# A change to a kernel

A Trainium2 kernel in raw Bass. Each change is traced through the code before it is run; then its result is given, and at the end why.

## The inputs

From the reference program:

~~~python
kernel_name = 'mk_seq_preln_d1_jaxref_r4_45c061'
~~~

The reference program's inputs, by name, type and shape:

~~~text
L0_attn_x: float32 [4, 512, 512]
L0_attn_Wq: float32 [512, 512]
L0_attn_Wk: float32 [512, 512]
L0_attn_Wv: float32 [512, 512]
L0_attn_Wo: float32 [512, 512]
L0_attn_Wg1: float32 [512, 32]
L0_attn_Wg2: float32 [32, 512]
L0_attn_norm_weight: float32 [512]
L0_ffn_gate_W_packed: int32 [4096, 256]
L0_ffn_gate_scales: float32 [4096, 16]
L0_ffn_up_W_packed: int32 [4096, 256]
L0_ffn_up_scales: float32 [4096, 16]
L0_ffn_down_W_packed: int32 [512, 2048]
L0_ffn_down_scales: float32 [512, 128]
~~~

## The kernel

This version passes the check below. Parts that the changes do not touch are left out, as marked.

~~~python
from contextlib import ExitStack
import numpy as np
import concourse.bass as bass
from concourse import mybir
from concourse.alu_op_type import AluOpType as ALU
ACT = mybir.ActivationFunctionType
F32 = mybir.dt.float32
F32R = mybir.dt.float32r
F16 = mybir.dt.float16
I32 = mybir.dt.int32
P = 128
BATCH, SEQ, EMBED = 4, 512, 512
HEADS, HD = 16, 32
MLP = 4096
KT = EMBED // P
CHUNKS = SEQ // P
TILES = BATCH * CHUNKS
QB = 4
BLK = 256
BLOCKS = MLP // BLK
UNITS = 3
PAIRS = 2 * BLOCKS
ROWS = TILES // 2
OPS = 7
# ... lines 25 to 27 left out
LN_EPS, RMS_EPS = 1e-5, 1e-6
RSQRT_SEED = 1597463007.0
GATE, UP, DOWN = range(UNITS)
# ... lines 31 to 33 left out
UNIT_BITS, UNIT_SCALE, UNIT_PARTS = (5, 7, 9), (6, 8, 10), (7, 9, 11)
# ... lines 35 to 54 left out
def build(nc, x, wq, wk, wv, wo, wg1, wg2, norm_w, packed, scales,
          rot, mask, decay_q, decay_k, lam_c, ident, out):
    ctx = ExitStack()
    with ctx:
        def sb(name, shape, dt=F32, scope=ctx):
            return scope.enter_context(nc.sbuf_tensor(name, shape, dt))
        def sem(name):
            return ctx.enter_context(nc.semaphore(name))
# ... lines 63 to 82 left out
        wuh = sb("wuh", [P, 2, OPS, P], F32R)
        wul = sb("wul", [P, 2, OPS, P], F32R)
        wdh = sb("wdh", [P, 2, 512], F32R)
        wdl = sb("wdl", [P, 2, 512], F32R)
        with ExitStack() as att:
            xn = sb("xn", [P, 512], F32, att)
            xth = sb("xth", [P, KT, P], F32R, att)
            sq = sb("sq", [P, 512], F32, att)
            oth = sb("oth", [P, KT, P], F32R, att)
            wo_h = sb("wo_h", [P, KT, 512], F32R, att)
            wo_l = sb("wo_l", [P, KT, 512], F32R, att)
            xg = sb("xg", [P, 512], F32, att)
            tg = sb("tg", [P, 512], F32, att)
            rb = sb("rb", [P, 2, 512], F32, att)
            qa = sb("qa", [P, 2, 512], F32, att)
            xtl = sb("xtl", [P, KT, P], F32R, att)
            kd = sb("kd", [P, 512], F32, att)
            g1s = sb("g1s", [P, KT, 4, HD], F32R, att)
            g2s = sb("g2s", [P, 512], F32R, att)
            g4 = sb("g4", [P, P], F32R, att)
            g4h = sb("g4h", [P, P], F32R, att)
            rotT = sb("rotT", [P, 2, CHUNKS, HD], F32, att)
            qr = sb("qr", [P, 2, 512], F32, att)
            dqT = sb("dqT", [P, KT, P], F32, att)
            qT = sb("qT", [P, KT, P], F32, att)
            kT = sb("kT", [P, KT, P], F32, att)
            maskT = sb("maskT", [P, QB, 512], F32, att)
            vs = sb("vs", [P, 2, 512], F32, att)
            qdT = sb("qdT", [P, KT, P], F32, att)
            st = sb("st", [P, KT, HD], F32, att)
            pr = sb("pr", [P, QB, 512], F32, att)
            otl = sb("otl", [P, KT, P], F32R, att)
            nw = sb("nw", [P, KT], F32, att)
            dkT = sb("dkT", [P, HEADS], F32, att)
            lamT = sb("lamT", [P, KT], F32, att)
            ms = sb("ms", [P, HEADS], F32, att)
            rr = sb("rr", [P, HEADS], F32, att)
            g1_in = pr[:, 1, 0:KT * HD].rearrange("p (k d) -> p k d", k=KT)
            g2_in = pr[:, 0, :]
        hx = [sb(f"hx{n}", [P, 512]) for n in range(4)]
        hh = [sb(f"hh{n}", [P, 512], F32R) for n in range(4)]
        hl = [sb(f"hl{n}", [P, 512], F32R) for n in range(4)]
        cxa = sb("cxa", [P, 512])
        cxb = sb("cxb", [P, 512])
        xoh1 = sb("xoh1", [P, OPS, 2, 512], F32R)
# ... lines 128 to 138 left out
        def x1_group(k):
            return X1_ORDER[k // 4], 2 * (k % 4), min(2, OPS - 2 * (k % 4)), x_stage[k // 4]
        bank = [ctx.enter_context(nc.psum_tensor(f"bank{n}", [P, 512], F32)) for n in range(8)]
        BQ, BK, BS, BV, BO = bank[0], bank[1], bank[2:6], bank[6], bank[7]
        GA, GB, GC = bank[0], bank[1], bank[6]
        UA, UB, UC = bank[2], bank[3], bank[4]
        BY = [bank[5], bank[7]]
        BY_LAST = [bank[n] for n in (5, 7, 0, 1, 6, 3, 5, 7)]
        BX = [bank[n] for n in X1_BANKS]
# ... lines 148 to 166 left out
        s_r1 = sem("s_r1")
        s_r2 = sem("s_r2")
        s_st0 = sem("s_st0")
        xn_done = sem("xn_done")
        xt_ps, xt_hi, xt_lo = sem("xt_ps"), sem("xt_hi"), sem("xt_lo")
        qk_ps, g1_ps, v_ps, gate_ps = sem("qk_ps"), sem("g1_ps"), sem("v_ps"), sem("gate_ps")
        g_hi, g_lo = sem("g_hi"), sem("g_lo")
        qk_silu = sem("qk_silu")
        v_sb, gate_tanh = sem("v_sb"), sem("gate_tanh")
        rope_a, rope_b, rope_c = sem("rope_a"), sem("rope_b"), sem("rope_c")
        kd_done = sem("kd_done")
        qkt_ps, qt_sb, kt_sb, qd_sb = sem("qkt_ps"), sem("qt_sb"), sem("kt_sb"), sem("qd_sb")
        score_ps, prob_sb = sem("score_ps"), sem("prob_sb")
        inter_ps, o_ps, kv_ps = sem("inter_ps"), sem("o_ps"), sem("kv_ps")
        oT_sb, ob_ps = sem("oT_sb"), sem("ob_ps")
        st_scaled, st_done = sem("st_scaled"), sem("st_done")
        xg_done, sq_done, ms_done, on_done = (sem("xg_done"), sem("sq_done"), sem("ms_done"),
                                              sem("on_done"))
        ot_ps, ot_hi, ot_lo, wo_ps = sem("ot_ps"), sem("ot_hi"), sem("ot_lo"), sem("wo_ps")
# ... lines 186 to 190 left out
        x1t_ps, x1t_hi, x1t_lo = sem("x1t_ps"), sem("x1t_hi"), sem("x1t_lo")
# ... lines 192 to 198 left out
        NT = 11
        def batches(eng, body, passage):
            for b in range(BATCH):
                for c in range(CHUNKS - 2 * (b == BATCH - 1)):
                    body(b, c)
            passage()
        def near_end(b, c, ahead):
            return isinstance(b, int) and b * CHUNKS + c + ahead >= TILES
        def at_start(b, c):
            return isinstance(b, int) and b == 0 and c == 0
        def wait(eng, signal, count):
            if not isinstance(count, int) or count > 0:
                eng.wait_ge(signal, count)
        def kvs(b, c):
            return b * (CHUNKS - 1) + c
# ... lines 214 to 218 left out
            def load_x(b):
                sp.dma_start(acc[:, 4 * b:4 * b + 4, :], xv[:, 4 * b:4 * b + 4, :]
                             ).then_inc(s_x[b], 16)
            def load_w(n, slot):
                for h in range(2):
                    sp.dma_start(w_in[:, slot, 1024 * h:1024 * h + 1024]
                                 .rearrange("p (k n) -> p k n", k=2),
                                 w_view[n][:, 2 * h:2 * h + 2, :]).then_inc(s_w[n][h], 16)
# ... lines 227 to 245 left out
            def load_unit(q, u):
                k = q * UNITS + u
                wait(sp, dq_bits, 5 * k)
                sp.dma_start(pk, packed[bass.ds(k, 1), :, :].rearrange("a p w -> p (a w)")
                             ).then_inc(s_pk, 16)
                wait(sp, dq_f, k)
                src = scales[bass.ds(k, 1), :, :].rearrange("a r w -> (a r) w")
                sp.dma_start(sc, src.unsqueeze(1).broadcast_to([8, 16, 512])
                             ).then_inc(s_sc, 16)
# ... lines 255 to 266 left out
        def _(act):
            A = nc.scalar.activation
            act.dma_start(idt[:], ident).then_inc(s_id, 16)
            act.dma_start(g1_in, wg1.rearrange("(k p) n -> p k n", p=P)).then_inc(s_g1, 16)
            def weight_hi(n, slot, h):
                act.wait_ge(s_w[n][h], 16)
                A(w_hi[n][:, 2 * h:2 * h + 2, :],
                  w_in[:, slot, 1024 * h:1024 * h + 1024].rearrange("p (k n) -> p k n", k=2),
                  ACT.Copy).then_inc(s_whi, 1)
            def wo_hi():
                act.wait_ge(s_nw, 16)
                for h in range(2):
                    act.wait_ge(s_w[3][h], 16)
                for k in range(KT):
                    A(w_hi[3][:, k, :], w_in[:, 0, 512 * k:512 * k + 512], ACT.Copy,
                      scale=nw[:, k:k + 1]).then_inc(s_whi, 1)
            def norm1(t, ln):
                act.wait_ge(s_r1, ln)
                act.wait_ge(xt_ps, t)
                A(xn[:], acc[:, bass.ds(t, 1), :].rearrange("p a d -> p (a d)"), ACT.Identity,
                  bias=nm1[:, bass.ds(t, 1)], scale=r1[:, bass.ds(t, 1)]).then_inc(xn_done, 1)
            def xt_hi_(t):
                act.wait_ge(xt_ps, t + 1)
                if t == 1:
                    A(oth[:], BO[:].rearrange("p (k t) -> p k t", k=KT), ACT.Copy
                      ).then_inc(xt_hi, 1)
                    return
                if t == 2:
                    act.wait_ge(v_ps, 1)
                    A(xth[:], BO[:].rearrange("p (k t) -> p k t", k=KT), ACT.Copy
                      ).then_inc(xt_hi, 1)
                    return
                act.wait_ge(v_ps, t)
                A(xth[:], BV[:].rearrange("p (k t) -> p k t", k=KT), ACT.Copy).then_inc(xt_hi, 1)
            def gate_low(t):
                act.wait_ge(g1_ps, t + 1)
                act.wait_ge(gate_ps, t)
                A(g4h[96:128, :], BS[3][96:128, 0:P], ACT.Copy)
                A(g4[0:96, :], BS[3][0:96, 0:P], ACT.Copy).then_inc(g_hi, 1)
            def silu_qk(t):
                act.wait_ge(qk_ps, t + 1)
                if not (isinstance(t, int) and t == 0):
                    act.wait_ge(rope_c, t)
                A(qa[:, 0, :], BQ[:], ACT.Silu)
                A(qa[:, 1, :], BK[:], ACT.Silu).then_inc(qk_silu, 1)
            def v_copy(t, par):
                act.wait_ge(v_ps, t + 1)
                if not (isinstance(t, int) and t < 2):
                    act.wait_ge(o_ps, t - 1)
                A(vs[:, par, :], BV[:], ACT.Copy).then_inc(v_sb, 1)
            def tanh_gate(t):
                act.wait_ge(gate_ps, t + 1)
                act.wait_ge(xg_done, t)
                A(tg[:], BS[3][:], ACT.Tanh, scale=0.5).then_inc(gate_tanh, 1)
            def ot_copy(t):
                act.wait_ge(o_ps, t + 1)
                act.wait_ge(on_done, t)
                A(xg[:], BO[:], ACT.Copy).then_inc(oT_sb, 1)
            def square(t):
                act.wait_ge(xg_done, t + 1)
                act.wait_ge(ot_ps, t)
                A(sq[:], xg[:], ACT.Square).then_inc(sq_done, 1)
            def ot_hi_(t):
                act.wait_ge(ot_ps, t + 1)
                act.wait_ge(wo_ps, t)
                A(oth[:], BO[:].rearrange("p (k t) -> p k t", k=KT), ACT.Copy).then_inc(ot_hi, 1)
            def wide_hi(k, n, dst, piece):
                act.wait_ge(s_sum, 4 * n + 4)
                A(dst[:, piece, :, :], ws[:, piece, :, :], ACT.Copy).then_inc(dq_hi, 1)
            def down_hi(k, piece):
                act.wait_ge(dq_f, k + 1)
                A(wdh[:, piece, :].rearrange("p (s m) -> p s m", s=4), ws[:, piece, 0:4, :],
                  ACT.Copy).then_inc(dq_hi, 1)
            act.wait_ge(s_id, 16)
            A(tg[:, 0:1], idt[:, 0:1], ACT.Silu)
# ... lines 342 to 347 left out
            norm1(1, 1)
            weight_hi(2, 2, 0)
            act.wait_ge(s_g1, 16)
            A(g1s[:], g1_in.unsqueeze(2).broadcast_to([P, KT, 4, HD]), ACT.Copy).then_inc(s_ghi, 1)
            weight_hi(2, 2, 1)
            silu_qk(0)
            xt_hi_(1)
            gate_low(0)
            act.wait_ge(s_g2, 16)
            A(g2s[:], g2_in, ACT.Copy).then_inc(s_ghi, 1)
            v_copy(0, 0)
            tanh_gate(0)
            def x1t_hi_(g):
                i, op, n, _ = x1_group(g)
                p, j = i // 4, i % 4
                act.wait_ge(x1t_ps, g + 1)
                A(xoh[p][:, op:op + n, :, P * j:P * j + P],
                  BX[g][:, 0:2 * n * P].rearrange("p (o a t) -> p o a t", o=n, a=2), ACT.Copy
                  ).then_inc(x1t_hi, 1)
            def qk_copies(t):
                act.wait_ge(qkt_ps, t + 1)
                act.wait_ge(score_ps, QB * t)
                A(qT[:], BS[0][:].rearrange("p (k t) -> p k t", k=KT), ACT.Copy).then_inc(qt_sb, 1)
                A(kT[:], BS[1][:].rearrange("p (k t) -> p k t", k=KT), ACT.Copy).then_inc(kt_sb, 1)
            def tile(b, c):
                t = CHUNKS * b + c
                if not at_start(b, c):
                    tanh_gate(t)
                qk_copies(t)
                if at_start(b, c):
                    norm1(2, 2)
                silu_qk(t + 1)
                gate_low(t + 1)
                if at_start(b, c):
                    xt_hi_(2)
                v_copy(t + 1, (c + 1) % 2)
                if not at_start(b, c):
                    ot_hi_(t - 1)
                    xt_hi_(t + 2)
                if not near_end(b, c, 3) and t != 1:
                    norm1(t + 3, 2 if t == 0 else 3 if t < 5 else 4 if t < 9 else 5)
                if t == 0:
# ... lines 390 to 401 left out
            def copy(dst, src, signal):
                A(dst, src[:], ACT.Copy).then_inc(signal, 1)
            def gelu_of(n, src):
                A(hx[n][:], src[:], ACT.Gelu_apprx_tanh).then_inc(h_gelu[n], 1)
            def high_of(n, pair):
                act.wait_ge(h_prod[n], pair + 1)
                A(hh[n][:], hx[n][:], ACT.Copy).then_inc(h_hi[n], 1)
            def x1(first, last):
                for g in range(first, last + 1):
                    x1t_hi_(g)
            def passage():
                s, t = TILES - 2, TILES - 1
                tanh_gate(s)
                qk_copies(s)
                silu_qk(t)
                gate_low(t)
                ot_hi_(s - 1)
                v_copy(t, t % 2)
                x1(0, 2)
                ot_copy(s)
                x1(3, 5)
                square(s)
# ... lines 424 to 465 left out
            def pair(q, p):
                P_ = 2 * q + p
# ... lines 468 to 522 left out
        def _(dve):
            V = nc.vector
            def newton(steps, v, n, r, base, scale, eps):
                vv, tt = nt_v[:, 0:n], nt_t[:, 0:n]
                k = [0]
                def done(ins):
                    k[0] += 1
                    ins.then_inc(steps, 1)
                    dve.wait_ge(steps, base + k[0])
                done(V.tensor_scalar(vv, v, scale, eps, ALU.mult, ALU.add))
# ... lines 533 to 541 left out
            def stats(first, last):
                for t in range(first, last):
                    V.bn_stats(bst1[:, t, :], acc[:, t, :]).then_inc(s_bn1, 1)
            def stats_r(first, last, turn):
                for t in range(first, last):
                    dve.wait_ge(s_bn1, t + 1)
                    V.bn_aggr(ln1[:, t, :], bst1[:, t, :]).then_inc(s_ln1, 1)
                dve.wait_ge(s_ln1, last)
                rows = slice(first, last)
                newton(s_ntl, ln1[:, rows, 1], last - first, r1[:, rows], NT * turn, 1.0, LN_EPS)
                for t in range(first, last, CHUNKS):
                    rows = slice(t, min(t + CHUNKS, last))
                    V.scalar_tensor_tensor(out=nm1[:, rows], in0=ln1[:, rows, 0], scalar=-1.0,
                                           in1=r1[:, rows], op0=ALU.mult, op1=ALU.mult
                                           ).then_inc(s_r1, 1)
            def weight_lo(n, slot, h):
                dve.wait_ge(s_whi, 2 * n + h + 1)
                V.tensor_tensor(w_lo[n][:, 2 * h:2 * h + 2, :],
                                w_in[:, slot, 1024 * h:1024 * h + 1024]
                                .rearrange("p (k n) -> p k n", k=2),
                                w_hi[n][:, 2 * h:2 * h + 2, :].bitcast(F32),
                                ALU.subtract).then_inc(s_wlo, 1)
            def wo_lo():
                dve.wait_ge(s_nw, 16)
                for k in range(KT):
                    dve.wait_ge(s_whi, 6 + k + 1)
                    V.scalar_tensor_tensor(out=w_lo[3][:, k, :],
                                           in0=w_in[:, 0, 512 * k:512 * k + 512],
                                           scalar=nw[:, k:k + 1], in1=w_hi[3][:, k, :].bitcast(F32),
                                           op0=ALU.mult, op1=ALU.subtract).then_inc(s_wlo, 1)
            def xt_lo_(t):
                dve.wait_ge(xt_hi, t + 1)
                if t == 1:
                    V.tensor_tensor(otl[:], BO[:].rearrange("p (k t) -> p k t", k=KT),
                                    oth[:].bitcast(F32), ALU.subtract).then_inc(xt_lo, 1)
                    return
                if t == 2:
                    V.tensor_tensor(xtl[:], BO[:].rearrange("p (k t) -> p k t", k=KT),
                                    xth[:].bitcast(F32), ALU.subtract).then_inc(xt_lo, 1)
                    return
                V.tensor_tensor(xtl[:], BV[:].rearrange("p (k t) -> p k t", k=KT),
                                xth[:].bitcast(F32), ALU.subtract).then_inc(xt_lo, 1)
            def gate_low(t):
                dve.wait_ge(g_hi, t + 1)
                V.tensor_tensor(g4[96:128, :], BS[3][96:128, 0:P], g4h[96:128, :].bitcast(F32),
                                ALU.subtract).then_inc(g_lo, 1)
            def gated(t):
                dve.wait_ge(ob_ps, t + 1)
                dve.wait_ge(gate_tanh, t + 1)
                dve.wait_ge(on_done, t)
                V.scalar_tensor_tensor(out=xg[:], in0=tg[:], scalar=1.0, in1=BS[2][:],
                                       op0=ALU.add, op1=ALU.mult).then_inc(xg_done, 1)
            def normed(t):
                dve.wait_ge(sq_done, t + 1)
                V.tensor_reduce(ms[:], sq[:].rearrange("p (h d) -> p h d", d=HD),
                                mybir.AxisListType.X, ALU.add).then_inc(ms_done, 1)
                dve.wait_ge(ms_done, t + 1)
                newton(s_nt, ms[:], HEADS, rr[:], NT * t, 1.0 / HD, 4 * RMS_EPS)
                V.tensor_tensor(sq[:].rearrange("p (h d) -> p h d", d=HD),
                                xg[:].rearrange("p (h d) -> p h d", d=HD),
                                rr[:].unsqueeze(2).broadcast_to([P, HEADS, HD]),
                                ALU.mult).then_inc(on_done, 1)
            def ot_lo_(t):
                dve.wait_ge(ot_hi, t + 1)
                V.tensor_tensor(otl[:], BO[:].rearrange("p (k t) -> p k t", k=KT),
                                oth[:].bitcast(F32), ALU.subtract).then_inc(ot_lo, 1)
            def add_x1(t):
                dve.wait_ge(wo_ps, t + 1)
                row = acc[:, bass.ds(t, 1), :].rearrange("p a d -> p (a d)")
                wo = BS[2] if t == TILES - 1 else BS[1] if t >= TILES - 3 else BK
                V.tensor_tensor(row, row, wo[:], ALU.add).then_inc(x1_done, 1)
                dve.wait_ge(x1_done, t + 1)
                V.bn_stats(bst1[:, bass.ds(t, 1), :].rearrange("p a d -> p (a d)"), row
                           ).then_inc(bst_done, 1)
# ... lines 616 to 631 left out
            def unit_scale(k):
                dve.wait_ge(dq_bits, 5 * k + 5)
                dve.wait_ge(s_sc, 16 * k + 16)
                wait(dve, dq_lo, 2 * k)
                V.scalar_tensor_tensor(out=ws[:, :, 0:4, :].rearrange("p a s m -> p a (s m)"),
                                       in0=nib.bitcast(F16).rearrange("p (w a) -> p a w", a=2),
                                       scalar=16384.0,
                                       in1=sc.unsqueeze(1).broadcast_to([P, 2, 512]),
                                       op0=ALU.mult, op1=ALU.mult).then_inc(dq_f, 1)
            def stats2(n):
                first, last = LN2_ROWS[n], LN2_ROWS[n + 1]
                rows = slice(first, last)
                dve.wait_ge(bst_done, last)
                for t in range(first, last):
                    V.bn_aggr(ln2[:, t, :], bst1[:, t, :]).then_inc(ln2_done, 1)
                dve.wait_ge(ln2_done, last)
                newton(s_ntl, ln2[:, rows, 1], last - first, r2[:, rows], NT * (4 + n), 1.0,
                       LN_EPS)
                V.scalar_tensor_tensor(out=nm2[:, rows], in0=ln2[:, rows, 0], scalar=-1.0,
                                       in1=r2[:, rows], op0=ALU.mult, op1=ALU.mult
                                       ).then_inc(s_r2, 1)
            def rope_of(b, c, t, ct):
                flat = "p a (h d) -> p (a h) d"
                dve.wait_ge(qk_silu, t + 1)
                dve.wait_ge(qkt_ps, t)
                if b is not None:
                    dve.wait_ge(kd_done, kvs(b, min(c + 1, CHUNKS - 1)))
                V.tensor_tensor(qr[:].rearrange(flat, d=HD), qa[:].rearrange(flat, d=HD),
                                rotT[:, 0, ct, :].unsqueeze(1).broadcast_to([P, 2 * HEADS, HD]),
                                ALU.mult).then_inc(rope_a, 1)
# ... lines 662 to 670 left out
            weight_lo(2, 2, 0)
            dve.wait_ge(s_ghi, 1)
            V.tensor_tensor(g1s[:, :, 2, :], g1_in, g1s[:, :, 2, :].bitcast(F32),
                            ALU.subtract).then_inc(s_glo, 1)
            weight_lo(2, 2, 1)
            dve.wait_ge(s_rot, 16)
            rope_of(None, 0, 0, 0)
            xt_lo_(1)
            gate_low(0)
            dve.wait_ge(s_x[0], 16)
            stats(2, 4)
            dve.wait_ge(s_ghi, 2)
            V.tensor_tensor(g2s[32:64, :], g2_in[32:64, :], g2s[32:64, :].bitcast(F32),
                            ALU.subtract).then_inc(s_glo, 1)
            stats_r(2, 4, 1)
            dve.wait_ge(s_x[1], 16)
            stats(4, 8)
            dve.wait_ge(s_tab, 16 * 4)
            def decayed_q(t):
                dve.wait_ge(qt_sb, t + 1)
                dve.wait_ge(o_ps, t)
                V.tensor_tensor(qdT[:], BS[0][:].rearrange("p (k t) -> p k t", k=KT), dqT[:],
                                ALU.mult).then_inc(qd_sb, 1)
            def masked(t):
                for r in range(QB):
                    dve.wait_ge(score_ps, QB * t + r + 1)
                    V.tensor_tensor(pr[:, r, :], BS[r][:], maskT[:, r, :],
                                    ALU.mult).then_inc(prob_sb, 1)
            def state(b, c, src):
                dve.wait_ge(kv_ps, kvs(b, c) + 1)
                if c:
                    dve.wait_ge(st_scaled, b * (CHUNKS - 2) + c)
                else:
                    dve.wait_ge(inter_ps, b * (CHUNKS - 1))
                kv = src[:, 0:KT * HD].rearrange("p (g d) -> p g d", g=KT)
                if c:
                    V.tensor_tensor(st[:], st[:], kv, ALU.add).then_inc(st_done, 1)
                else:
                    V.tensor_copy(st[:], kv).then_inc(st_done, 1)
            def x1t_lo_(g):
                i, op, n, _ = x1_group(g)
                p, j = i // 4, i % 4
                dve.wait_ge(x1t_hi, g + 1)
                if g == 2:
                    dve.wait_ge(x1t_ps, 4)
                if g == 19:
                    dve.wait_ge(wo_ps, TILES)
                part = (slice(None), slice(op, op + n), slice(None), slice(P * j, P * j + P))
                V.tensor_tensor(xol[p][part],
                                BX[g][:, 0:2 * n * P].rearrange("p (o a t) -> p o a t", o=n, a=2),
                                xoh[p][part].bitcast(F32), ALU.subtract).then_inc(x1t_lo, 1)
            def tile(b, c):
                t = CHUNKS * b + c
                if not at_start(b, c):
                    normed(t - 1)
                decayed_q(t)
                gate_low(t + 1)
                if at_start(b, c):
                    xt_lo_(2)
                rope_of(b, c, t + 1, (c + 1) % CHUNKS)
                if not at_start(b, c):
                    ot_lo_(t - 1)
                masked(t)
                if not at_start(b, c):
                    xt_lo_(t + 2)
                    add_x1(t - 1)
# ... lines 737 to 759 left out
            def add_y(pair, rows, j):
                dve.wait_ge(y_ps, ROWS * pair + j + 1)
                row = acc[:, ROWS * rows + j, :]
                V.tensor_tensor(row, row, BY[j % 2][:], ALU.add).then_inc(y_add, 1)
            def add_y_last(j):
                dve.wait_ge(y_ps, ROWS * (PAIRS - 1) + j + 1)
                row = acc[:, ROWS + j, :]
                V.tensor_tensor(row, row, BY_LAST[j][:], ALU.add).then_inc(y_add, 1)
            def total(dst, a, b, signal):
                V.tensor_tensor(dst, a[:], b, ALU.add).then_inc(signal, 1)
            def prod(n, src, pair):
                dve.wait_ge(h_gelu[n], pair + 1)
                V.tensor_tensor(hx[n][:], hx[n][:], src[:], ALU.mult).then_inc(h_prod[n], 1)
            def low_of(n, pair):
                dve.wait_ge(h_hi[n], pair + 1)
                V.tensor_tensor(hl[n][:], hx[n][:], hh[n][:].bitcast(F32), ALU.subtract
                                ).then_inc(h_lo[n], 1)
            def up_22(pair):
                dve.wait_ge(u_copy, 3 * pair + 3)
                dve.wait_ge(u_ps, 7 * pair + 5)
                total(cxa[:], UC, cxa[:], u_sum)
                dve.wait_ge(u_sum, 3 * pair + 2)
                prod(C22, cxa, pair)
            def up_21(pair):
                dve.wait_ge(u_ps, 7 * pair + 6)
                prod(C21, UA, pair)
            def up_12(pair):
                dve.wait_ge(u_ps, 7 * pair + 7)
                total(UC[:], UC, cxb[:], u_sum)
            def x1(first, last):
                for g in range(first, last + 1):
                    x1t_lo_(g)
            def passage():
                s, t = TILES - 2, TILES - 1
                normed(s - 1)
                decayed_q(s)
                gate_low(t)
                ot_lo_(s - 1)
                rope_of(BATCH - 1, s % CHUNKS, t, t % CHUNKS)
                masked(s)
                x1(0, 3)
                gated(s)
                x1(4, 5)
# ... lines 803 to 845 left out
            def pair(q, p):
                P_ = 2 * q + p
                ready = isinstance(q, int) and q == 0
                last = isinstance(q, int) and q == BLOCKS - 1
                def y(j):
                    add_y(P_ - 1, 1 - p, j)
# ... lines 852 to 922 left out
            def decay_k_(b, c, t):
                pool.wait_ge(rope_c, t + 1)
                pool.wait_ge(kv_ps, kvs(b, c))
                nc.gpsimd.tensor_tensor(kd[:].rearrange("p (h d) -> p h d", d=HD),
                                        qr[:, 1, :].rearrange("p (h d) -> p h d", d=HD),
                                        dkT[:].unsqueeze(2).broadcast_to([P, HEADS, HD]),
                                        ALU.mult).then_inc(kd_done, 1)
            def scaled(b, c):
                pool.wait_ge(inter_ps, kvs(b, c))
                pool.wait_ge(st_done, kvs(b, c))
                nc.gpsimd.tensor_tensor(st[:], st[:], lamT[:].unsqueeze(2)
                                        .broadcast_to([P, KT, HD]), ALU.mult
                                        ).then_inc(st_scaled, 1)
            def part(op):
                return ws[:, :, op, :]
# ... lines 938 to 950 left out
            def wide_lo(k, hi, lo, pieces=(0, 1)):
                for piece in pieces:
                    pool.wait_ge(dq_hi, 2 * k + piece + 1)
                    nc.gpsimd.tensor_tensor(lo[:, piece, :, :], ws[:, piece, :, :],
                                            hi[:, piece, :, :].bitcast(F32), ALU.subtract
                                            ).then_inc(dq_lo, 1)
            def down_lo(k, pieces=(0, 1)):
                for piece in pieces:
                    pool.wait_ge(dq_hi, 2 * k + piece + 1)
                    nc.gpsimd.tensor_tensor(wdl[:, piece, :].rearrange("p (s m) -> p s m", s=4),
                                            ws[:, piece, 0:4, :],
                                            wdh[:, piece, :].bitcast(F32)
                                            .rearrange("p (s m) -> p s m", s=4), ALU.subtract
                                            ).then_inc(dq_lo, 1)
# ... lines 965 to 972 left out
                def x(op):
                    return src[:, 256 * op:256 * op + 256]
                def half(t, h):
                    return acc[:, t, 256 * h:256 * h + 256].rearrange("p (m n) -> p n m", n=2)
# ... lines 977 to 993 left out
            def unit_lo(t, piece):
                if t == UNIT_PARTS[GATE]:
                    wide_lo(GATE, wgh, wgl, (piece,))
                if t == UNIT_PARTS[UP]:
                    wide_lo(UP, wuh, wul, (piece,))
                if t == UNIT_PARTS[DOWN]:
                    down_lo(DOWN, (piece,))
# ... lines 1001 to 1015 left out
            def passage():
                rope_b_(TILES - 1, CHUNKS - 1)
                scaled(BATCH - 1, CHUNKS - 2)
                for n in range(2, 8):
                    x1_sums(n)
            batches(pool, tile, passage)
            def pair(q, p):
                ready = isinstance(q, int) and q == 0
                last = isinstance(q, int) and q == BLOCKS - 1
                if p == 1 and not ready:
                    down_lo(3 * q + DOWN)
                if p == 1 and not last:
                    unit_sums(3 * q + 3 + GATE, 2 * q + 2 + GATE)
                    wide_lo(3 * q + 3 + GATE, wgh, wgl)
                if p == 0 and not ready:
                    unit_sums(3 * q + UP, 2 * q + UP)
                    wide_lo(3 * q + UP, wuh, wul)
            blocks(pool, pair)
        @block.tensor
        def _(pe):
            def split3(dst, ws, xs, start, stop):
                (w_h, w_l), (x_h, x_l) = ws, xs
                pe.matmul(dst, w_h, x_h, start=start, stop=False)
                pe.matmul(dst, w_h, x_l, start=False, stop=False)
                return pe.matmul(dst, w_l, x_h, start=False, stop=stop)
            def project(dst, n, halves=None, x=(xth, xtl)):
                for k in range(KT):
                    if halves and k in (0, 2):
                        pe.wait_ge(halves[0], halves[1] + k // 2)
                    ins = split3(dst[:], (x[0][:, k, :], x[1][:, k, :]),
                                 (w_hi[n][:, k, :], w_lo[n][:, k, :]), k == 0, k == KT - 1)
                return ins
            def transposes(dst, src):
                for k in range(KT):
                    ins = pe.transpose(dst[:, P * k:P * k + P], src[:, P * k:P * k + P], idt[:])
                return ins
            def x_transpose(t):
                pe.wait_ge(xn_done, t + 1)
                if isinstance(t, int) and t == 1:
                    transposes(BO, xn).then_inc(xt_ps, 1)
                    return
                if isinstance(t, int) and t == 2:
                    pe.wait_ge(xt_lo, 2)
                    transposes(BO, xn).then_inc(xt_ps, 1)
                    return
                pe.wait_ge(v_sb, t)
                transposes(BV, xn).then_inc(xt_ps, 1)
            def qk_transpose(t):
                pe.wait_ge(rope_c, t + 1)
                transposes(BS[0], qr[:, 0, :])
                transposes(BS[1], qr[:, 1, :]).then_inc(qkt_ps, 1)
            def q_ready(t):
                pe.wait_ge(xt_hi, t + 1)
                pe.wait_ge(xt_lo, t + 1)
                pe.wait_ge(qk_silu, t)
            def q_part(k, x=(xth, xtl)):
                split3(BQ[:], (x[0][:, k, :], x[1][:, k, :]), (w_hi[0][:, k, :], w_lo[0][:, k, :]),
                       k == 0, k == KT - 1)
            def x_of(t):
                return (oth, otl) if t == 1 else (xth, xtl)
            def k_project(t):
                pe.wait_ge(qk_silu, t)
                if not (isinstance(t, int) and t < 3):
                    pe.wait_ge(x1_done, t - 2)
                first = isinstance(t, int) and t == 0
                project(BK, 1, (s_wlo, 3) if first else None, x_of(t)).then_inc(qk_ps, 1)
            def gate1(t):
                pe.wait_ge(gate_tanh, t)
                xh, xl = x_of(t)
                for k in range(KT):
                    g1 = g1s[:, k, :, :].rearrange("p r d -> p (r d)")
                    pe.matmul(BS[3][:, 0:P], g1, xh[:, k, :], start=(k == 0), stop=False)
                    ins = pe.matmul(BS[3][:, 0:P], g1, xl[:, k, :], start=False,
                                    stop=(k == KT - 1))
                ins.then_inc(g1_ps, 1)
            def v_project(t):
                first = isinstance(t, int) and t == 0
                project(BV, 2, (s_wlo, 5) if first else None, x_of(t)).then_inc(v_ps, 1)
            def gate2(t):
                pe.wait_ge(g_lo, t + 1)
                pe.wait_ge(prob_sb, QB * t)
                pe.matmul(BS[3][:], g4[:], g2s[:], start=True, stop=True).then_inc(gate_ps, 1)
            def o_transpose(t):
                pe.wait_ge(on_done, t + 1)
                transposes(BO, sq).then_inc(ot_ps, 1)
            def o_ready(t):
                pe.wait_ge(ot_lo, t + 1)
                if not (isinstance(t, int) and t == 0):
                    pe.wait_ge(x1_done, t)
            def o_part(k, dst):
                ins = split3(dst[:], (oth[:, k, :], otl[:, k, :]),
                             (w_hi[3][:, k, :], w_lo[3][:, k, :]), k == 0, k == KT - 1)
                if k == KT - 1:
                    ins.then_inc(wo_ps, 1)
            def scores(g):
                for r in range(QB):
                    ins = pe.matmul(BS[r][:, P * g:P * g + P], kT[32 * r:32 * r + 32, g, :],
                                    qT[32 * r:32 * r + 32, g, :], start=True, stop=True)
                    if g == KT - 1:
                        ins.then_inc(score_ps, 1)
            def inter():
                for g in range(KT):
                    for r in range(QB):
                        rows = slice(HD * r, HD * r + HD)
                        ins = pe.matmul(BO[rows, P * g:P * g + P], st[rows, g, :], qdT[rows, g, :],
                                        start=(g == 0), stop=False, skip_group_check=True)
                ins.then_inc(inter_ps, 1)
            def intra(t, c):
                pe.wait_ge(prob_sb, QB * t + QB)
                for g in range(KT):
                    for r in range(QB):
                        h = QB * g + r
                        ins = pe.matmul(BO[HD * r:HD * r + HD, P * g:P * g + P],
                                        vs[:, c % 2, HD * h:HD * h + HD],
                                        pr[:, r, P * g:P * g + P],
                                        start=(c == 0 and g == 0), stop=(g == KT - 1),
                                        skip_group_check=True)
                ins.then_inc(o_ps, 1)
            def kv_product(b, c, dst):
                pe.wait_ge(kd_done, kvs(b, c) + 1)
                for g in range(KT):
                    for r in range(QB):
                        head = slice(HD * (QB * g + r), HD * (QB * g + r) + HD)
                        ins = pe.matmul(dst[HD * r:HD * r + HD, HD * g:HD * g + HD], kd[:, head],
                                        vs[:, c % 2, head], start=True, stop=True)
                ins.then_inc(kv_ps, 1)
            def o_back(t):
                pe.wait_ge(oT_sb, t + 1)
                for k in range(KT):
                    ins = pe.transpose(BS[2][:, P * k:P * k + P], xg[:, P * k:P * k + P], idt[:])
                ins.then_inc(ob_ps, 1)
            def x1(first, last):
                for g in range(first, last + 1):
                    i, op, n, src = x1_group(g)
                    same = [k for k in range(g) if X1_BANKS[k] == X1_BANKS[g]]
                    pe.wait_ge(xs_done, 8 * (g // 4) + (4, 5, 7, 8)[g % 4])
                    if same:
                        pe.wait_ge(x1t_lo, same[-1] + 1)
                    for k in range(2 * n):
                        ins = pe.transpose(BX[g][:, P * k:P * k + P],
                                           src[:, 256 * op + P * k:256 * op + P * k + P], idt[:])
                    ins.then_inc(x1t_ps, 1)
            def product(dst, w, slot, p, op, start, signal):
                for a in range(2):
                    w_h, w_l = w[0][:, a, slot, :], w[1][:, a, slot, :]
                    x_h, x_l = xoh[p][:, op, a, :], xol[p][:, op, a, :]
                    pe.matmul(dst[:], w_h, x_h, start=start and a == 0, stop=False,
                              skip_group_check=True)
                    pe.matmul(dst[:], w_h, x_l, start=False, stop=False, skip_group_check=True)
                    ins = pe.matmul(dst[:], w_l, x_h, start=False, stop=a == 1,
                                    skip_group_check=True)
                ins.then_inc(signal, 1)
            def gate(dst, slot, p, op, start):
                product(dst, (wgh, wgl), slot, p, op, start, g_ps)
            def up(dst, slot, p, op, start):
                product(dst, (wuh, wul), slot, p, op, start, u_ps)
            def cleared(n):
                for _ in range(n):
                    pe.matmul(BV[:], qdT[:, 0, :], qdT[:].rearrange("p k t -> p (k t)"),
                              start=True, stop=True)
# ... lines 1176 to 1199 left out
            def tile(b, c):
# ... lines 1201 to 1212 left out
                    o_transpose(t - 1)
                pe.wait_ge(qt_sb, t + 1)
                pe.wait_ge(kt_sb, t + 1)
                pe.wait_ge(qd_sb, t + 1)
                if not at_start(b, c):
                    pe.wait_ge(xg_done, t)
                pe.wait_ge(g_lo, t + 2)
                for g in range(KT):
                    scores(g)
                if not at_start(b, c):
                    x_transpose(t + 2)
                if at_start(b, c):
                    q_ready(2)
# ... lines 1226 to 1238 left out
                if c < CHUNKS - 1:
                    pe.wait_ge(v_sb, t + 2)
                    pe.wait_ge(xt_lo, t + 3)
                    kv_product(b, c, BV)
                if at_start(b, c):
# ... lines 1244 to 1254 left out
            def passage():
# ... lines 1256 to 1261 left out
                pe.wait_ge(st_done, kvs(b, c - 1))
                v_project(t)
                pe.wait_ge(qt_sb, s + 1)
                pe.wait_ge(kt_sb, s + 1)
                pe.wait_ge(qd_sb, s + 1)
                pe.wait_ge(xg_done, s)
                pe.wait_ge(g_lo, t + 1)
                for g in range(KT):
                    scores(g)
                pe.wait_ge(qk_silu, t + 1)
                x1(0, 0)
                pe.wait_ge(ot_lo, s)
                inter()
                pe.wait_ge(v_sb, t + 1)
# ... lines 1276 to 1300 left out
                x1(13, 13)
                pe.wait_ge(ot_lo, t)
                inter()
                x1(14, 15)
# ... lines 1305 to 1322 left out
                gate(GA, S3, 0, T3, False)
                pe.wait_ge(ot_lo, t + 1)
                pe.wait_ge(xg_done, t + 1)
                for k in range(KT):
# ... lines 1327 to 1358 left out
            def down(pair, p, j, dst, order=(0, 1), halves=(True, True)):
                n = j // 4
                for r in order:
                    if not halves[order.index(r)]:
                        continue
                    h = ((C11, C12), (C21, C22))[r][n]
                    ins = split3(dst[:], (hh[h][:, P * (j % 4):P * (j % 4) + P],
                                          hl[h][:, P * (j % 4):P * (j % 4) + P]),
                                 (wdh[:, r, :], wdl[:, r, :]), r == order[0], r == order[1])
                if halves[1]:
                    ins.then_inc(y_ps, 1)
            def pair(q, p):
                P_ = 2 * q + p
                ready = isinstance(q, int) and q == 0
                def rows(*js):
                    for j in js:
                        if j == 0:
                            if p == 1:
                                pe.wait_ge(dq_lo, 6 * q + 6)
                            pe.wait_ge(h_lo[C11], P_)
                            pe.wait_ge(h_lo[C21], P_)
                        if j == 4:
                            pe.wait_ge(h_lo[C12], P_)
                            pe.wait_ge(h_lo[C22], P_)
                        wait(pe, y_add, 8 * P_ - 8 + j - 1)
                        down(P_ - 1, 1 - p, j, BY[j % 2])
                def up_21(pair, p_):
                    pe.wait_ge(u_copy, 3 * pair + 3)
                    up(UA, A22, p_, T4, False)
                def up_12(pair, p_):
                    pe.wait_ge(u_sum, 3 * pair + 2)
                    up(UC, S4, p_, B22, False)
# ... lines 1391 to 1453 left out
def blocks(eng, pair):
    pair(0, 1)
    with eng.Fori(1, BLOCKS - 1) as q:
        pair(q, 0)
        pair(q, 1)
    pair(BLOCKS - 1, 0)
    pair(BLOCKS - 1, 1)
def lay_out(inputs):
    def wide(w, last):
        return w.reshape(BLOCKS, P, 2, 2, last).transpose(0, 4, 3, 2, 1).reshape(BLOCKS, last, 512)
# ... lines 1464 to 1474 left out
def kernel(**inputs):
# ... lines 1476 to 1481 left out
    args = {n: nc.dram_tensor(n + "_dram", a.shape, mybir.dt.from_np(a.dtype),
                              kind="ExternalInput").ap() for n, a in arrays.items()}
    out = nc.dram_tensor("out_dram", (BATCH, SEQ, EMBED), F32, kind="ExternalOutput").ap()
# ... lines 1485 to 1488 left out
~~~

## The check

Each version is built for the chip and then run in the instruction-level simulator with its race detector on. The run must end, and the outputs must be finite and agree with the reference within bounds. A version can fail by a data race, a semaphore race, a deadlock, NaN or inf, wrong values, a read of memory that it has not written, or a refusal by the build. The simulator fills memory that was never written with NaN and refuses most reads of bytes that still belong to an earlier tile.

## Change 1, to the kernel above

~~~diff
--- before.py
+++ after.py
@@ -86,17 +86,16 @@
         wdl = sb("wdl", [P, 2, 512], F32R)
         with ExitStack() as att:
             xn = sb("xn", [P, 512], F32, att)
-            xth = sb("xth", [P, KT, P], F32R, att)
+            gs = sb("gs", [P, 4, P], F32, att)
             sq = sb("sq", [P, 512], F32, att)
-            oth = sb("oth", [P, KT, P], F32R, att)
+            kd = sb("kd", [P, 512], F32, att)
             wo_h = sb("wo_h", [P, KT, 512], F32R, att)
             wo_l = sb("wo_l", [P, KT, 512], F32R, att)
             xg = sb("xg", [P, 512], F32, att)
             tg = sb("tg", [P, 512], F32, att)
             rb = sb("rb", [P, 2, 512], F32, att)
             qa = sb("qa", [P, 2, 512], F32, att)
-            xtl = sb("xtl", [P, KT, P], F32R, att)
-            kd = sb("kd", [P, 512], F32, att)
+            xt = sb("xt", [P, 2, KT, P], F32R, att)
             g1s = sb("g1s", [P, KT, 4, HD], F32R, att)
             g2s = sb("g2s", [P, 512], F32R, att)
             g4 = sb("g4", [P, P], F32R, att)
@@ -111,12 +110,14 @@
             qdT = sb("qdT", [P, KT, P], F32, att)
             st = sb("st", [P, KT, HD], F32, att)
             pr = sb("pr", [P, QB, 512], F32, att)
-            otl = sb("otl", [P, KT, P], F32R, att)
+            ot = sb("ot", [P, 2, KT, P], F32R, att)
             nw = sb("nw", [P, KT], F32, att)
             dkT = sb("dkT", [P, HEADS], F32, att)
             lamT = sb("lamT", [P, KT], F32, att)
             ms = sb("ms", [P, HEADS], F32, att)
             rr = sb("rr", [P, HEADS], F32, att)
+            xth, xtl = xt[:, 0, :, :], xt[:, 1, :, :]
+            oth, otl = ot[:, 0, :, :], ot[:, 1, :, :]
             g1_in = pr[:, 1, 0:KT * HD].rearrange("p (k d) -> p k d", k=KT)
             g2_in = pr[:, 0, :]
         hx = [sb(f"hx{n}", [P, 512]) for n in range(4)]
@@ -170,6 +171,7 @@
         xn_done = sem("xn_done")
         xt_ps, xt_hi, xt_lo = sem("xt_ps"), sem("xt_hi"), sem("xt_lo")
         qk_ps, g1_ps, v_ps, gate_ps = sem("qk_ps"), sem("g1_ps"), sem("v_ps"), sem("gate_ps")
+        g1_sb, gate_sum = sem("g1_sb"), sem("gate_sum")
         g_hi, g_lo = sem("g_hi"), sem("g_lo")
         qk_silu = sem("qk_silu")
         v_sb, gate_tanh = sem("v_sb"), sem("gate_tanh")
@@ -288,21 +290,25 @@
             def xt_hi_(t):
                 act.wait_ge(xt_ps, t + 1)
                 if t == 1:
-                    A(oth[:], BO[:].rearrange("p (k t) -> p k t", k=KT), ACT.Copy
+                    A(oth, BO[:].rearrange("p (k t) -> p k t", k=KT), ACT.Copy
                       ).then_inc(xt_hi, 1)
                     return
                 if t == 2:
                     act.wait_ge(v_ps, 1)
-                    A(xth[:], BO[:].rearrange("p (k t) -> p k t", k=KT), ACT.Copy
+                    A(xth, BO[:].rearrange("p (k t) -> p k t", k=KT), ACT.Copy
                       ).then_inc(xt_hi, 1)
                     return
                 act.wait_ge(v_ps, t)
-                A(xth[:], BV[:].rearrange("p (k t) -> p k t", k=KT), ACT.Copy).then_inc(xt_hi, 1)
+                A(xth, BV[:].rearrange("p (k t) -> p k t", k=KT), ACT.Copy).then_inc(xt_hi, 1)
             def gate_low(t):
+                act.wait_ge(gate_sum, t + 1)
+                act.wait_ge(gate_ps, t)
+                A(g4h[96:128, :], gs[96:128, 1, :], ACT.Copy)
+                A(g4[0:96, :], gs[0:96, 1, :], ACT.Copy).then_inc(g_hi, 1)
+            def gate_copy(t):
                 act.wait_ge(g1_ps, t + 1)
-                act.wait_ge(gate_ps, t)
-                A(g4h[96:128, :], BS[3][96:128, 0:P], ACT.Copy)
-                A(g4[0:96, :], BS[3][0:96, 0:P], ACT.Copy).then_inc(g_hi, 1)
+                act.wait_ge(gate_sum, t)
+                A(gs[:, 0, :], BS[3][:, 0:P], ACT.Copy).then_inc(g1_sb, 1)
             def silu_qk(t):
                 act.wait_ge(qk_ps, t + 1)
                 if not (isinstance(t, int) and t == 0):
@@ -329,7 +335,7 @@
             def ot_hi_(t):
                 act.wait_ge(ot_ps, t + 1)
                 act.wait_ge(wo_ps, t)
-                A(oth[:], BO[:].rearrange("p (k t) -> p k t", k=KT), ACT.Copy).then_inc(ot_hi, 1)
+                A(oth, BO[:].rearrange("p (k t) -> p k t", k=KT), ACT.Copy).then_inc(ot_hi, 1)
             def wide_hi(k, n, dst, piece):
                 act.wait_ge(s_sum, 4 * n + 4)
                 A(dst[:, piece, :, :], ws[:, piece, :, :], ACT.Copy).then_inc(dq_hi, 1)
@@ -351,6 +357,7 @@
             A(g1s[:], g1_in.unsqueeze(2).broadcast_to([P, KT, 4, HD]), ACT.Copy).then_inc(s_ghi, 1)
             weight_hi(2, 2, 1)
             silu_qk(0)
+            gate_copy(0)
             xt_hi_(1)
             gate_low(0)
             act.wait_ge(s_g2, 16)
@@ -377,9 +384,10 @@
                 if at_start(b, c):
                     norm1(2, 2)
                 silu_qk(t + 1)
-                gate_low(t + 1)
+                gate_copy(t + 1)
                 if at_start(b, c):
                     xt_hi_(2)
+                gate_low(t + 1)
                 v_copy(t + 1, (c + 1) % 2)
                 if not at_start(b, c):
                     ot_hi_(t - 1)
@@ -414,6 +422,7 @@
                 tanh_gate(s)
                 qk_copies(s)
                 silu_qk(t)
+                gate_copy(t)
                 gate_low(t)
                 ot_hi_(s - 1)
                 v_copy(t, t % 2)
@@ -572,18 +581,23 @@
             def xt_lo_(t):
                 dve.wait_ge(xt_hi, t + 1)
                 if t == 1:
-                    V.tensor_tensor(otl[:], BO[:].rearrange("p (k t) -> p k t", k=KT),
-                                    oth[:].bitcast(F32), ALU.subtract).then_inc(xt_lo, 1)
+                    V.tensor_tensor(otl, BO[:].rearrange("p (k t) -> p k t", k=KT),
+                                    oth.bitcast(F32), ALU.subtract).then_inc(xt_lo, 1)
                     return
                 if t == 2:
-                    V.tensor_tensor(xtl[:], BO[:].rearrange("p (k t) -> p k t", k=KT),
-                                    xth[:].bitcast(F32), ALU.subtract).then_inc(xt_lo, 1)
+                    V.tensor_tensor(xtl, BO[:].rearrange("p (k t) -> p k t", k=KT),
+                                    xth.bitcast(F32), ALU.subtract).then_inc(xt_lo, 1)
                     return
-                V.tensor_tensor(xtl[:], BV[:].rearrange("p (k t) -> p k t", k=KT),
-                                xth[:].bitcast(F32), ALU.subtract).then_inc(xt_lo, 1)
+                V.tensor_tensor(xtl, BV[:].rearrange("p (k t) -> p k t", k=KT),
+                                xth.bitcast(F32), ALU.subtract).then_inc(xt_lo, 1)
+            def sum_gate(t):
+                dve.wait_ge(g1_sb, t + 1)
+                dve.wait_ge(g_hi, t)
+                V.tensor_tensor(gs[:, 1, :], gs[:, 0, :], BS[3][:, P:2 * P], ALU.add
+                                ).then_inc(gate_sum, 1)
             def gate_low(t):
                 dve.wait_ge(g_hi, t + 1)
-                V.tensor_tensor(g4[96:128, :], BS[3][96:128, 0:P], g4h[96:128, :].bitcast(F32),
+                V.tensor_tensor(g4[96:128, :], gs[96:128, 1, :], g4h[96:128, :].bitcast(F32),
                                 ALU.subtract).then_inc(g_lo, 1)
             def gated(t):
                 dve.wait_ge(ob_ps, t + 1)
@@ -603,8 +617,8 @@
                                 ALU.mult).then_inc(on_done, 1)
             def ot_lo_(t):
                 dve.wait_ge(ot_hi, t + 1)
-                V.tensor_tensor(otl[:], BO[:].rearrange("p (k t) -> p k t", k=KT),
-                                oth[:].bitcast(F32), ALU.subtract).then_inc(ot_lo, 1)
+                V.tensor_tensor(otl, BO[:].rearrange("p (k t) -> p k t", k=KT),
+                                oth.bitcast(F32), ALU.subtract).then_inc(ot_lo, 1)
             def add_x1(t):
                 dve.wait_ge(wo_ps, t + 1)
                 row = acc[:, bass.ds(t, 1), :].rearrange("p a d -> p (a d)")
@@ -674,6 +688,7 @@
                             ALU.subtract).then_inc(s_glo, 1)
             weight_lo(2, 2, 1)
             dve.wait_ge(s_rot, 16)
+            sum_gate(0)
             rope_of(None, 0, 0, 0)
             xt_lo_(1)
             gate_low(0)
@@ -724,9 +739,10 @@
                 if not at_start(b, c):
                     normed(t - 1)
                 decayed_q(t)
-                gate_low(t + 1)
+                sum_gate(t + 1)
                 if at_start(b, c):
                     xt_lo_(2)
+                gate_low(t + 1)
                 rope_of(b, c, t + 1, (c + 1) % CHUNKS)
                 if not at_start(b, c):
                     ot_lo_(t - 1)
@@ -793,6 +809,7 @@
                 s, t = TILES - 2, TILES - 1
                 normed(s - 1)
                 decayed_q(s)
+                sum_gate(t)
                 gate_low(t)
                 ot_lo_(s - 1)
                 rope_of(BATCH - 1, s % CHUNKS, t, t % CHUNKS)
@@ -1081,12 +1098,11 @@
                 project(BK, 1, (s_wlo, 3) if first else None, x_of(t)).then_inc(qk_ps, 1)
             def gate1(t):
                 pe.wait_ge(gate_tanh, t)
-                xh, xl = x_of(t)
+                x = ot if isinstance(t, int) and t == 1 else xt
                 for k in range(KT):
-                    g1 = g1s[:, k, :, :].rearrange("p r d -> p (r d)")
-                    pe.matmul(BS[3][:, 0:P], g1, xh[:, k, :], start=(k == 0), stop=False)
-                    ins = pe.matmul(BS[3][:, 0:P], g1, xl[:, k, :], start=False,
-                                    stop=(k == KT - 1))
+                    ins = pe.matmul(BS[3][:, 0:2 * P].rearrange("p (a t) -> p a t", a=2),
+                                    g1s[:, k, :, :].rearrange("p r d -> p (r d)"), x[:, :, k, :],
+                                    start=(k == 0), stop=(k == KT - 1))
                 ins.then_inc(g1_ps, 1)
             def v_project(t):
                 first = isinstance(t, int) and t == 0
@@ -1216,7 +1232,7 @@
                 pe.wait_ge(qd_sb, t + 1)
                 if not at_start(b, c):
                     pe.wait_ge(xg_done, t)
-                pe.wait_ge(g_lo, t + 2)
+                pe.wait_ge(gate_sum, t + 2)
                 for g in range(KT):
                     scores(g)
                 if not at_start(b, c):
@@ -1265,7 +1281,7 @@
                 pe.wait_ge(kt_sb, s + 1)
                 pe.wait_ge(qd_sb, s + 1)
                 pe.wait_ge(xg_done, s)
-                pe.wait_ge(g_lo, t + 1)
+                pe.wait_ge(gate_sum, t + 1)
                 for g in range(KT):
                     scores(g)
                 pe.wait_ge(qk_silu, t + 1)
~~~

### Trace

1. Hunks in order.
- Attention scope: `xth` becomes `gs` [P,4,P] F32, `oth` becomes `kd`, `xtl` plus `kd` become `xt` [P,2,KT,P], and `otl` becomes `ot` [P,2,KT,P]. The four old names become views.
- New semaphores `g1_sb`, `gate_sum`.
- ACT: the views are written. `gate_low` reads `gs[:, 1, :]`. New `gate_copy` reads BS[3] columns 0:128 into `gs[:, 0, :]`. Calls are placed in the prologue, `tile` and `passage`. In tile 0, `gate_low(1)` moves behind `xt_hi_(2)`.
- DVE: new `sum_gate` adds BS[3] columns 128:256. `gate_low` reads `gs`. In tile 0 it moves behind `xt_lo_(2)`.
- PE: `gate1` issues one 256-column matmul per k. The waits before `scores` change from `g_lo` to `gate_sum`.

2. Is the new matmul legal and equal in value? `x[:, :, k, :]` is [128, 2, 128], with partition dim 0, then step 512 elements, then step 1. The output is 256 contiguous fp32 columns, 1 KiB of one 2 KiB bank. The Trainium skill's PSUM page says that a first_mm matmul clears the bits of the whole bank. Only k=0 has `start`, and all four k write the same 256 columns, so columns 0:128 hold the product with the high part and 128:256 the product with the low part. Their sum is the former accumulation, in another order. `gs` is fp32 and the split into `g4`/`g4h` is unchanged in form. Values agree up to fp32 rounding.

3. Are the operands legal? `sum_gate` has one SBUF and one PSUM input. DVE `gate_low` has two SBUF inputs, both starting at partition 96, the same quadrant. `gs[:, 2:4, :]` is never touched, so its unwritten bytes are never read. `.bitcast(F32)` on `oth` and `xth` is between 4-byte types on a view.

4. Bank 5, t=0: PE `gate1(0)` sets `g1_ps`=1. ACT reads columns 0:128 and sets `g1_sb`=1. DVE waits `g1_sb` >= 1, reads 128:256, and sets `gate_sum`=1. The two reads of one bank are therefore serial. `gate2(0)` overwrites the bank after `g_lo` >= 1, which follows `g_hi` >= 1, which follows `gate_sum` >= 1. Closed by `act.wait_ge(gate_sum, t + 1)`.

5. Could the weaker wait before `scores` let PE overwrite bytes still needed? For t=0, scores(0) write BS[3] after `gate_sum` >= 2, when `sum_gate(1)` has finished. That instruction itself waited for `g1_sb` >= 2, so both PSUM reads are finished. The later ACT and DVE splits read `gs` and no longer BS[3]. `gate2(1)` still waits `g_lo` >= 2 and `prob_sb` >= 4. A middle tile t=6 uses `gate_sum` >= 8 from `sum_gate(7)`, which has the same shape. In the passage, s=14 and t=15: `gate_sum` >= 16 comes from `sum_gate(15)`. The counts match one increment per tile 0..15.

6. Reuse of `gs`. `gate_copy(t)` rewrites half 0 after `gate_sum` >= t, so the reader `sum_gate(t-1)` is done. `sum_gate(t)` rewrites half 1 after `g_hi` >= t, so both ACT reads of t-1 are done. Is the DVE read in `gate_low(t-1)` also finished? `gate1(t)` waits `gate_tanh` >= t, tanh waited `gate_ps` >= t, `gate2(t-1)` waited `g_lo` >= t. `g1_ps`, then `g1_sb`, carry that to `sum_gate(t)`. The semaphore chain closes it without leaning on queue order. DVE's read of its own sum goes through `g_hi`, which ACT raises after `gate_sum`.

7. Reuse of `g4` and `g4h`: ACT still has `act.wait_ge(gate_ps, t)`, so `gate2(t-1)` has read `g4`, and it had waited for the DVE part.

8. Deadlock in the prologue? ACT runs `silu_qk(0)`, `gate_copy(0)`, `xt_hi_(1)`, `gate_low(0)`. DVE runs `sum_gate(0)` before `rope_of(None, 0, 0, 0)`, after both `weight_lo(2, ...)` and the `g1s` subtraction. A cycle would need PE to place `gate1(0)` behind `qk_transpose(0)` or behind `xt_lo` >= 2. PE lines 1176 to 1199 are left out, so this stays open; no printed line shows that placement.

9. Deadlock in tile 0? ACT: `gate_copy(1)` (`g1_ps` 2, `gate_sum` 1), `xt_hi_(2)` (`xt_ps` 3, `v_ps` 1), then `gate_low(1)`. DVE: `sum_gate(1)` (`g1_sb` 2, `g_hi` 1), `xt_lo_(2)`, `gate_low(1)`. PE issues `q_ready(2)` after scores(0), needing `xt_hi` and `xt_lo` 3. The transpose of tile 2 skips the printed call after scores (`if not at_start`); its own call is among left-out lines. Scores(0) no longer need `g_lo` 2, so they need only `gate_sum` 2, which both queues reach before the tile-2 split. No cycle in the printed lines.

10. Later tiles: ACT `gate_low(t+1)` now needs DVE to pass `normed(t-1)` and `decayed_q(t)`. Those need `sq_done` t and `qt_sb` t+1; `qk_copies(t)` is ahead in the ACT queue, and `o_ps` t belongs to the preceding tile. In the passage, ACT `gate_copy(15)` precedes `gate_low(15)` and DVE `sum_gate(15)` precedes its `gate_low(15)`. They meet.

11. Overlays after the scope closes. From its base in KiB: hx0..3 take 0 to 8, hh 8 to 16, hl 16 to 24, cxa/cxb 24 to 28, `xoh1` 28 to 56. Old offsets: xth 2, oth 6, xtl 36, kd 38, otl 78.5 to 80.5. New: gs 2, kd 6, xt 36 to 40, ot 78.5 to 82.5, small tables behind it. Scope growth is 2 KiB.

12. Do early writes into later tensors hit moved data? `kd` lies under hx3, first written in the MLP, while its last reader is `kv_product` of tile 14. `gs` lies under hx1, last read by `gate_low(15)`. `xt` lies under `xoh1` ops 2; `xth` was last read by `v_project(15)`, early in the passage.

13. `oth` is used until the last `o_part` and leaves hx3 for 78.5. If the next 28 KiB tensor (lines 128 to 138 are left out) is the low counterpart from 56 to 84, `ot` covers part of op 5 (a=1, j=1..3) and op 6 (a=0 all j, a=1 j=0). The old `otl` touched op 6, a=0, j=0. The printed guard is `if g == 19: dve.wait_ge(wo_ps, TILES)`; group 19 is op 6 of the fifth row. If that row is j=0 of p=1, this is the first write over `ot`, and everything later on DVE follows that wait. `ms` and `rr` move to about 82.5, op 6, a=1, j=1, also later. The scope ends near 82.7, under 84, so the total would not grow. This rests partly on unseen declarations.

14. Weighing. The riskiest printed new access is the overwrite of BS[3] by scores under `gate_sum`; `dve.wait_ge(g1_sb, t + 1)` together with that wait closes it. Remaining risks are the hidden PE prologue order and the `ot` overlay. No fault is found in the printed lines, so the forecast is a pass.

Verdict before the run: it passes the check (chance of passing: 80 in 100).

### Result

The version passed the check. It also gave the right result on a Trainium2 chip.

## Why change 1 passed

A near version failed with a data race:

~~~text
RaceCondition: Single-core race (core 0)
WRITE(xg) without proper synchronization with prior op READ(xoh1) which is DVE instruction #575, but this WRITE is only synchronized with DVE instructions through #571.
Prior Instruction I-2415 : DVE TensorTensor wait:S[x1t_hi]>=17 out=[dt.float32r@xol1_set:[[7168, 128], [512, 4], [1, 128]]] in=[dt.float32@bank5_set:[[512, 128], [1, 512]], dt.float32@xoh1_set:[[7168, 128], [512, 4], [1, 128]]] op=AluOpType.subtract  update:S[x1t_lo]++1
[cut]
~~~

From that version to this one:

~~~diff
--- before.py
+++ after.py
@@ -87,7 +87,7 @@
         with ExitStack() as att:
             xn = sb("xn", [P, 512], F32, att)
-            xt = sb("xt", [P, 2, KT, P], F32R, att)
+            gs = sb("gs", [P, 4, P], F32, att)
             sq = sb("sq", [P, 512], F32, att)
-            ot = sb("ot", [P, 2, KT, P], F32R, att)
+            kd = sb("kd", [P, 512], F32, att)
             wo_h = sb("wo_h", [P, KT, 512], F32R, att)
             wo_l = sb("wo_l", [P, KT, 512], F32R, att)
@@ -96,5 +96,5 @@
             rb = sb("rb", [P, 2, 512], F32, att)
             qa = sb("qa", [P, 2, 512], F32, att)
-            kd = sb("kd", [P, 512], F32, att)
+            xt = sb("xt", [P, 2, KT, P], F32R, att)
             g1s = sb("g1s", [P, KT, 4, HD], F32R, att)
             g2s = sb("g2s", [P, 512], F32R, att)
@@ -111,4 +111,5 @@
             st = sb("st", [P, KT, HD], F32, att)
             pr = sb("pr", [P, QB, 512], F32, att)
+            ot = sb("ot", [P, 2, KT, P], F32R, att)
             nw = sb("nw", [P, KT], F32, att)
             dkT = sb("dkT", [P, HEADS], F32, att)
@@ -116,5 +117,4 @@
             ms = sb("ms", [P, HEADS], F32, att)
             rr = sb("rr", [P, HEADS], F32, att)
-            gs = sb("gs", [P, 2, P], F32, att)
             xth, xtl = xt[:, 0, :, :], xt[:, 1, :, :]
             oth, otl = ot[:, 0, :, :], ot[:, 1, :, :]
~~~

The attention buffers share addresses with tensors allocated after their scope closes, so the declaration order decides who overlaps whom. In the passing version `xn`, `gs`, `sq`, `kd`, `wo_h` and `wo_l` take 2+2+2+2+8+8 = 24 KiB. `xg` then lies at 24 to 26 KiB, under `cxa`, exactly as before the change, and `xoh1` starts at 28 KiB (24 of `hx`, `hh` and `hl`, 4 of `cxa` and `cxb`).

The near version put `xt` and `ot`, 4 KiB each, in the places of `gs` and `kd`. That pushed `xg` to 28 to 30 KiB, onto `xoh1` op 0, a=0. The message names DVE I-2415, waiting `x1t_hi` >= 17, so group 16 of `x1t_lo_`. It reads ops 0 and 1 of `xoh1` while a later write of `xg` is ordered only behind DVE #571, not #575. The writer is cut; likely `ot_copy` of the last tile. No `xg` wait covers that read, since the two names were never meant to overlap there.

What keeps it right is `kd = sb("kd", [P, 512], F32, att)` and the 2 KiB `gs` before `wo_h`. The larger `ot` further back is held by `if g == 19: dve.wait_ge(wo_ps, TILES)` if, as step 13 supposes, `xol1` follows `xoh1` and the fifth row has j=0; those lines are left out. The rule comes from the message, the addresses from the printed shapes.

The trace in hindsight. The forecast was right. Steps 11 to 13 reach the decisive matter, the overlay, and their offsets recount correctly: `xt` 36 to 40 KiB, `ot` 78.5 to 82.5. They follow only the buffers that moved and never say that `xg` stays at 24 KiB, which is what the near version broke. Steps 4 to 7 close the new gate chain soundly. Step 8 rested on the left-out PE prologue, step 9 partly on left-out lines, and step 13 on the unseen tensor after `xoh1` and the unseen group order. The pass settles these doubts for the simulator, and the correct chip result agrees.

To carry over. When buffers in a closed scope are resized or reordered, add up the new offset of every later buffer too, moved or not, and check each against the tensors that reuse those bytes while its last reads or writes are still pending.
